# A change to a kernel

A Trainium2 kernel in raw Bass for eight cores. Each change is traced through the code before it is run; then its result is given, and at the end why.

## The inputs

From the reference program:

~~~python
kernel_name = 'mk_decoder_preln_d1_seqx_r4_e43b97'
~~~

The reference program's inputs, by name, type and shape, before any split over the cores:

~~~text
x: float32 [16, 112, 512]
ctx_2048: float32 [16, 375, 512]
mask_BxS2_ik0: int32 [16, 375]
L0_attn_Wq: float32 [512, 512]
L0_attn_Wk: float32 [512, 512]
L0_attn_Wv: float32 [512, 512]
L0_attn_Wo: float32 [512, 512]
L0_attn_Wdown: float32 [32, 32]
L0_attn_Wup: float32 [32, 32]
L0_xattn_Wq: float32 [512, 512]
L0_xattn_bq: float32 [512]
L0_xattn_Wk: float32 [512, 512]
L0_xattn_bk: float32 [512]
L0_xattn_Wv: float32 [512, 512]
L0_xattn_bv: float32 [512]
L0_xattn_Wo: float32 [512, 512]
L0_xattn_bo: float32 [512]
L0_xattn_ln_gamma: float32 [512]
L0_xattn_ln_beta: float32 [512]
L0_xattn_residual_scale: float32 []
L0_ffn_W1: float32 [2048, 512]
L0_ffn_W2: float32 [512, 2048]
L0_ffn_W3: float32 [2048, 512]
~~~

## The kernel

This version passes the check below. Parts that the changes do not touch are left out, as marked.

~~~python
import math
from contextlib import ExitStack
import concourse.bass as bass
from concourse import mybir
F32 = mybir.dt.float32
F32R = mybir.dt.float32r
I32 = mybir.dt.int32
ALU = mybir.AluOpType
ACT = mybir.ActivationFunctionType
AX_X = mybir.AxisListType.X
CORES = 8
B, T, D = 16, 112, 512
NB = B // CORES
S = 375
H, DH = 16, 32
F = 2048
P = 128
KC = D // P
HQ = P // DH
PT = NB * T
QT = HQ * T
KT = 3
KP = S // KT
SE = S + 1
EPS = 1e-5
SCALE = float(DH) ** -0.5
CLIP = 50.0
TOP, BOTTOM = math.exp(CLIP), math.exp(-CLIP)
HC = 256
CHUNKS = F // HC
FT = F // P
HSCALE = float(F) ** -0.5
W2T = 4
PIECES = FT // W2T
UNITS = NB * HQ
TILES = NB * KT
HALF = CHUNKS // 2
WORK = [(0, c, None) for c in range(HALF)] + [(None, c, t) for c in range(HALF, CHUNKS) for t in range(2)] + [(1, c, None) for c in range(HALF)]
DONE = [(0, c) for c in range(HALF)] + [(None, c) for c in range(HALF, CHUNKS)] + [(1, c) for c in range(HALF)]
TURNS = [p for p, piece in enumerate(WORK) if piece[2] is None]
LEVELS = [(2, 0, 0), (2, 0, 1), (4, 0, 0), (2, None, 2), (2, None, 3), (4, None, 1), (8, 0, 0), (2, 1, 0), (2, 1, 1), (4, 1, 0), (8, 1, 0)]
QUADS = (0, 2, 1, 3)
SLOT = {"wk": 7, "wv": 1, "ctx0": 2, "xk": 3, "ctx1": 4, "wo": 6, "xv": 5, "xo": 0, "f0": 1, "f1": 3, "f2": 6, "f3": 2, "f4": 7, "f5": 4,
        "f6": 5, "f7": 0, "g0": 7, "g1": 4, "g2": 5, "g3": 0}
SPLITS = list(SLOT)
SLOTS = 8
FREE = {"xq": (("k_ready", 2),), "xo": (("q_ready", 2),), "f0": (("v_ready", 2),), "f1": (("ck_ready", 8),), "f2": (("y1_ready", 2),),
        "f3": (("cv_ready", 3),), "f4": (("cq_ready", 2),), "f5": (("cv_ready", 6),), "f6": (("cv_ready", 6),),
        "f7": (("y2_ready", 2),), "g0": (("rows_ready", HALF + 2),), "g1": (("rows_ready", HALF + 4),),
        "g2": (("rows_ready", HALF + 6),), "g3": (("rows_ready", HALF + 8),)}
LATE_HI = {2: (("f5", 0),), 3: (("f5", 1),), 4: (("f6", 0),), 5: (("f6", 1),), 6: (("f7", 0), ("f7", 1)), 7: (("g0", 0),), 8: (("g0", 1),),
           9: (("g1", 0),), 10: (("g1", 1),), 11: (("g2", 0),), 12: (("g2", 1),), 13: (("g3", 0),), 14: (("g3", 1),)}
LATE_LO = {3: (("f5", 0), ("f5", 1)), 4: (("f6", 0),), 5: (("f6", 1),), 6: (("f7", 0), ("f7", 1)), 7: (("g0", 0),), 8: (("g0", 1),),
           9: (("g1", 0),), 10: (("g1", 1),), 11: (("g2", 0),), 12: (("g2", 1),)}
ROW_PARTS = ("wo",)
WARM = (15, 1, 3)
def split_count(name, half):
    return 2 * SPLITS.index(name) + half + 1
def level_count(width, j, n):
    return 2 * LEVELS.index((width, j, n)) + 2
def tokens(j):
    return slice(0, PT) if j is None else slice(j * T, (j + 1) * T)
def f32(ap):
    return ap.bitcast(F32)
def three_pass(pe, out, w, m, start, stop, **kind):
    pe.matmul(out, w[0], m[0], start=start, stop=False, **kind)
    pe.matmul(out, w[0], m[1], start=False, stop=False, **kind)
    return pe.matmul(out, w[1], m[0], start=False, stop=stop, **kind)
def both(pair, *index):
    return [part[index] for part in pair]
SEMS = ("zeroed padded ones_done consts_done ident_in diag_in blocks_done had_in small_in wide_in bo_in "
        "stats_done aggr_done veps_done rstd_done xn_done xt_ready x32_done wq_hi wq_lo xt_hi_done xt_lo_done "
        "folds_ready folds_done split_hi split_lo "
        "k_ready ks_done q_ready qraw_done qf_ready qs_done v_ready v_done "
        "ck_ready ck_done cv_ready cv_done "
        "sc_ready mx_done sub_done exp_done sum_done rtotal_done norm_done pt_ready pt_done av_ready oraw_done "
        "of_ready ot_hi_done ot_lo_done y1_ready x1_done "
        "cq_ready q2_done cs_ready clip_done cexp_done cav_ready "
        "rz_done on_done bo_done cot_hi cot_lo y2_ready ystats_done yaggr_done ysc_step yg_done xb_done x2_done "
        "mask_step rs_step gamma_done rows_ready rsilu_done rhf_done turned ht_done hd_ready odd_done near_step "
        "fly_step hid_hi_done hid_lo_done y3_ready out_ready out_done").split()
def build(nc, dram):
    with ExitStack() as scope:
        home = {}
        cursor = [nc.sbuf_base]
        def sb(name, shape, dt=F32):
            home[name] = -(-cursor[0] // 32) * 32
            cursor[0] = home[name] + 4 * math.prod(shape[1:])
            return nc.alloc_sbuf_tensor_at(name, shape, dt, offset=home[name])
        def over(name, first, at, shape, dt=F32):
            return nc.alloc_sbuf_tensor_at(name, shape, dt, offset=home[first] + 4 * at)
        def sem(name):
            return scope.enter_context(nc.semaphore(name))
        s = {n: sem(n) for n in SEMS}
        x_in = [sem(f"x_in_{j}") for j in range(NB)]
        arrived = {(n, h): sem(f"in_{n}_{h}") for n in SPLITS + ["xq"] for h in range(2)}
        wq_in = [sem(f"in_wq_{c}") for c in range(KC)]
        slots = [[sb(f"slot{n}_{part}", [P, KC * D], F32R) for part in ("hi", "lo")] for n in range(SLOTS)]
        raw = [over(f"raw{n}", f"slot{n}_lo", 0, [P, KC * D]) for n in range(SLOTS)]
        xq = raw[7][:].rearrange("p (c d) -> p c d", c=KC)
        x = sb("x", [T, NB, D])
        xn = sb("xn", [T, NB, D])
        xt = [sb(f"xt_{part}", [P, KC, PT], F32R) for part in ("hi", "lo")]
        ident = sb("ident", [P, P])
        had = sb("had", [P, P])
        fold_q, fold_v = sb("fold_q", [P, P]), sb("fold_v", [P, P])
        gamma, beta = sb("gamma", [T, D]), sb("beta", [T, D])
        bv = sb("bv", [KP, D])
        ones = sb("ones", [KP, T])
        eps, minus_half = sb("eps", [P, NB]), sb("minus_half", [P, NB])
        bq, bk = sb("bq", [P, KC]), sb("bk", [P, KC])
        mask, maskf, bound = sb("mask", [KP, TILES], I32), sb("maskf", [KP, TILES]), sb("bound", [KP, TILES])
        rs, rs2 = sb("rs", [P, 1]), sb("rs2", [P, 1])
        st, mv = sb("st", [T, NB, 6]), sb("mv", [T, NB, 2])
        veps, rstd = sb("veps", [T, NB]), sb("rstd", [T, NB])
        yst, ymv, ysc = sb("yst", [T, NB, 6]), sb("ymv", [T, NB, 2]), sb("ysc", [T, NB, 2])
        mx = sb("mx", [T, 2, KC])
        total, rtotal = sb("total", [T, 2, KC]), sb("rtotal", [T, 2, KC])
        blocks = sb("blocks", [DH, 2, DH])
        fence, fence_act = sb("fence", [1, 1]), sb("fence_act", [1, 1])
        stage = sb("stage", [P, 13888])
        k2 = stage[:, 0:NB * KC * SE].rearrange("p (j c s) -> p j c s", j=NB, c=KC)
        v2 = stage[0:KP, 3008:3008 + TILES * D].rearrange("p (j k d) -> p j k d", j=NB, k=KT)
        x32 = stage[:, 6080:6080 + KC * PT].rearrange("p (c n) -> p c n", c=KC)
        q2 = stage[:, 6976:6976 + KC * PT].rearrange("p (c n) -> p c n", c=KC)
        oraw = stage[:, 6976:6976 + NB * QT].rearrange("p (j n) -> p j n", j=NB)
        ks, qs, qraw = (stage[:, at:at + KC * PT].rearrange("p (c n) -> p c n", c=KC) for at in (7872, 8768, 9664))
        e = stage[0:T, 9664:9664 + 4 * QT].rearrange("t (b c q) -> t b c q", b=4, c=KC)
        e2 = stage[0:KP, 7872:7872 + 2 * HQ * QT].rearrange("p (b h n) -> p b h n", b=2, h=HQ)
        pt = stage[0:T, 11456:11456 + 2 * QT].rearrange("t (b n) -> t b n", b=2)
        down_bd, up_bd = stage[:, 11456:11456 + P], stage[:, 11456 + P:11456 + 2 * P]
        v = stage[0:T, 12352:12352 + NB * D].rearrange("t (j d) -> t j d", j=NB)
        rz = stage[:, 12352:12352 + 2 * PT].rearrange("p (b h t) -> p b h t", b=2, h=2)
        on = stage[:, 12800:12800 + 2 * PT].rearrange("p (b h t) -> p b h t", b=2, h=2)
        bo = stage[0:T, 13376:13376 + D]
        fly = [stage[:, n * FT * PT:(n + 1) * FT * PT].rearrange("p (f t) -> p f t", f=FT) for n in range(2)]
        hid = [over("hid_hi", "stage", 2 * FT * PT, [P, FT, PT], F32R), over("hid_lo", "stage", FT * PT, [P, FT, PT], F32R)]
        rows_h = stage[0:T, 10752:10752 + 2 * HC].rearrange("t (i n) -> t i n", n=HC)
        gs = stage[0:T, 11264:11264 + 2 * HC].rearrange("t (b n) -> t b n", b=2)
        gc = stage[:, 11264:11264 + 2 * HC].rearrange("p (b n) -> p b n", b=2)[:, :, 0:PT]
        ht = stage[:, 11776:11776 + 2 * PT].rearrange("p (b n) -> p b n", b=2)
        bank = [scope.enter_context(nc.psum_tensor(f"bank{n}", [P, 512], F32)) for n in range(8)]
        def out_bank(j, pair):
            return bank[4 + 2 * j + pair]
        def weight(name):
            return [part[:].rearrange("p (c d) -> p c d", c=KC) for part in slots[SLOT[name]]]
        def context(n):
            return [part[:, 0:KC * SE].rearrange("p (c s) -> p c s", c=KC) for part in slots[SLOT[f"ctx{n}"]]]
        def chunk(c):
            return [part[:].rearrange("p (two c d) -> p c two d", two=2, c=KC) for part in slots[SLOT[f"f{c}"]]]
        def halves(name, half):
            src = raw[SLOT[name]]
            if name[:3] == "ctx":
                r = slice(2 * half, 2 * half + 2)
                return [a[:, 0:KC * SE].rearrange("p (c s) -> p c s", c=KC)[:, r, 0:S] for a in [src] + slots[SLOT[name]]]
            r = slice(half * KC * D // 2, (half + 1) * KC * D // 2)
            return [a[:, r] for a in [src] + slots[SLOT[name]]]
        block = scope.enter_context(nc.Block())
        @block.sync
        def _(sp):
            def load(name, parts=range(2)):
                for sem_name, value in FREE.get(name, ()):
                    sp.wait_ge(s[sem_name], value)
                for half in parts:
                    if name in ROW_PARTS:
                        src = dram[name].rearrange("(h r) (m n) -> r h m n", h=HQ, m=KC)
                        dst = raw[SLOT[name]][:].rearrange("p (h n) -> p h n", h=HQ)
                        two = slice(2 * half, 2 * half + 2)
                        for mt in range(KC):
                            sp.dma_start(dst[DH * mt:DH * (mt + 1), two], src[:, two, mt]).then_inc(arrived[name, half], 16)
                    elif name[:3] == "ctx":
                        src = dram[name].rearrange("p (c s) -> p c s", c=KC)[:, 2 * half:2 * half + 2]
                        sp.dma_start(halves(name, half)[0], src).then_inc(arrived[name, half], 16)
                    else:
                        n = KC * D // 2
                        dst = raw[7 if name == "xq" else SLOT[name]][:, half * n:(half + 1) * n]
                        sp.dma_start(dst, dram[name][:, half * n:(half + 1) * n]).then_inc(arrived[name, half], 16)
            for j in range(NB):
# ... lines 179 to 193 left out
            load("xv")
            sp.dma_start(bv[:], dram["bv"].to_broadcast([KP, D])).then_inc(s["wide_in"], 16)
            load("xq")
            load("xo")
# ... lines 198 to 208 left out
        def _(pool):
            inverted = [0]
            def inverse_deviation(r, j):
                inverted[0] += 1
                pool.wait_ge(s["aggr_done"], NB * r + j + 1)
                pool.tensor_tensor(veps[:, j:j + 1], mv[:, j, 1:2], eps[0:T, j:j + 1], ALU.add).then_inc(s["veps_done"], 1)
                pool.wait_ge(s["veps_done"], inverted[0])
                pool.tensor_tensor(rstd[:, j:j + 1], veps[:, j:j + 1], minus_half[0:T, j:j + 1], ALU.pow).then_inc(s["rstd_done"], 1)
            def normalise(u):
                pool.wait_ge(s["rtotal_done"], u + 1)
                pool.tensor_tensor(e[:, u % 4], e[:, u % 4], rtotal[:, u % 2].unsqueeze(2).to_broadcast([T, KC, T]),
                                   ALU.mult).then_inc(s["norm_done"], 1)
            def delta_scale(j):
                pool.wait_ge(s["yaggr_done"], j + 1)
                pool.tensor_scalar(ysc[:, j, 0:1], ymv[:, j, 1:2], rs2[0:T], EPS, ALU.mult, ALU.add).then_inc(s["ysc_step"], 1)
                pool.wait_ge(s["ysc_step"], 2 * j + 1)
                pool.tensor_tensor(ysc[:, j, 1:2], ysc[:, j, 0:1], minus_half[0:T, 0:1], ALU.pow).then_inc(s["ysc_step"], 1)
            def add_beta(j):
                pool.tensor_tensor(x[:, j], x[:, j], beta[:], ALU.add).then_inc(s["xb_done"], 1)
            pool.memset(ones[:], 1.0).then_inc(s["ones_done"], 1)
            pool.memset(down_bd, 0.0).then_inc(s["zeroed"], 1)
            pool.memset(up_bd, 0.0).then_inc(s["zeroed"], 1)
            pool.memset(eps[:], EPS).then_inc(s["consts_done"], 1)
            pool.memset(minus_half[:], -0.5).then_inc(s["consts_done"], 1)
            for n in range(NB):
                for part in context(n):
                    pool.memset(f32(part[:, :, S:SE]), 0.0).then_inc(s["padded"], 1)
            pool.wait_ge(s["consts_done"], 2)
            for j in range(NB):
                inverse_deviation(0, j)
            pool.wait_ge(s["diag_in"], 32)
            pool.wait_ge(s["zeroed"], 2)
            pool.wait_ge(s["rstd_done"], NB)
            for g in range(HQ):
                r = slice(DH * g, DH * g + DH)
                for n, dst in enumerate((down_bd, up_bd)):
                    if g or n:
                        pool.wait_ge(s["blocks_done"], 2 * g + n)
                    pool.tensor_copy(dst[r, r], blocks[:, n]).then_inc(s["blocks_done"], 1)
            for u in range(UNITS):
                normalise(u)
            pool.wait_ge(s["wide_in"], 48)
            pool.wait_ge(s["rs_step"], 2)
            pool.tensor_scalar(gamma[:], gamma[:], rs[0:T], None, ALU.mult).then_inc(s["gamma_done"], 1)
            for j in range(NB):
                inverse_deviation(1, j)
            for j in range(NB):
                pool.wait_ge(s["xn_done"], NB + j + 1)
                add_beta(j)
            for j in range(NB):
                delta_scale(j)
                inverse_deviation(2, j)
        @block.tensor
        def _(pe):
            def split_ready(name, half=None):
                pe.wait_ge(s["split_lo"], split_count(name, 1 if half is None else half))
            def multiply_ones(times):
                for _ in range(times):
                    pe.matmul(bank[4][0:T, 0:T], ones[:], ones[:], start=True, stop=True)
            def transpose_x(r, j, out):
                pe.wait_ge(s["xn_done"], NB * r + j + 1)
                for c in range(KC):
                    last = pe.transpose(out[:, c * T:(c + 1) * T], xn[:, j, c * P:(c + 1) * P], ident[0:T, 0:T])
                last.then_inc(s["xt_ready"], 1)
            def project(name, out, ready, cs=range(KC)):
                w = [part[:].rearrange("p (c d) -> p c d", c=KC) for part in slots[0 if name == "wq" else SLOT[name]]]
                for c in cs:
                    if name == "wq":
                        pe.wait_ge(s["wq_lo"], c + 1)
                    elif c % 2 == 0:
                        split_ready(name, c // 2)
                    for low in range(2):
                        if name == "wq" and c == 0:
                            pe.wait_ge(s["xt_lo_done" if low else "xt_hi_done"], NB)
                        for mt in range(KC):
                            at, m = out[mt // 2][:, mt % 2 * PT:(mt % 2 + 1) * PT], slice(mt * P, (mt + 1) * P)
                            first, done = c == 0 and low == 0 and mt % 2 == 0, c == KC - 1 and low == 1
                            last = pe.matmul(at, w[0][:, c, m], xt[low][:, c], start=first, stop=done, skip_group_check=True)
                            if not low:
                                pe.matmul(at, w[1][:, c, m], xt[0][:, c], start=False, stop=False, skip_group_check=True)
                            if done and mt % 2:
                                last.then_inc(s[ready], 1)
            def cross_query(j, out):
                for half in range(2):
                    pe.wait_ge(arrived["xq", half], 16)
                for mt in range(KC):
                    for c in range(KC):
                        last = pe.matmul(out[:, mt * T:(mt + 1) * T], xq[:, c, mt * P:(mt + 1) * P], x32[:, c, j * T:(j + 1) * T],
                                         start=c == 0, stop=c == KC - 1)
                last.then_inc(s["cq_ready"], 1)
            def rows(name, j, out):
                w = weight(name)
                for c in range(KC):
                    last = three_pass(pe, out, both(xt, slice(None), c, slice(j * T, (j + 1) * T)), both(w, slice(None), c), c == 0, c == KC - 1)
                return last
            def context_keys(n, mt):
                w, ctx, out = weight("xk"), context(n), bank[4 + mt % 2]
                for c in range(KC):
                    last = three_pass(pe, out[:, 0:SE], both(w, slice(None), c, slice(mt * P, (mt + 1) * P)),
                                      both(ctx, slice(None), c), c == 0, c == KC - 1)
                last.then_inc(s["ck_ready"], 1)
            def context_values(n, kt, out):
                w, ctx = weight("xv"), context(n)
                for c in range(KC):
                    last = three_pass(pe, out[0:KP, :], both(ctx, slice(None), c, slice(kt * KP, (kt + 1) * KP)),
                                      both(w, slice(None), c), c == 0, c == KC - 1)
                last.then_inc(s["cv_ready"], 1)
            def scores(us):
                for u in us:
                    if u >= 4:
                        pe.wait_ge(s["pt_done"], u - 3)
                for mt in range(KC):
                    for u in us:
                        j, h = u // HQ, u % HQ
                        r, tokens = slice(DH * h, DH * (h + 1)), slice(j * T, (j + 1) * T)
                        last = pe.matmul(bank[h][0:T, mt * T:(mt + 1) * T], qs[r, mt, tokens], ks[r, mt, tokens], start=True, stop=True)
                        if mt == KC - 1:
                            last.then_inc(s["sc_ready"], 1)
            def transpose_p(u):
                pe.wait_ge(s["norm_done"], u + 1)
                for mt in range(KC):
                    last = pe.transpose(bank[u % HQ][0:T, mt * T:(mt + 1) * T], e[:, u % 4, mt], ident[0:T, 0:T])
                last.then_inc(s["pt_ready"], 1)
            def attend(u):
                j, h = u // HQ, u % HQ
                pe.wait_ge(s["pt_done"], u + 1)
                for mt in range(KC):
                    head = mt * HQ + h
                    last = pe.matmul(bank[6 + j][DH * mt:DH * (mt + 1), h * T:(h + 1) * T], v[:, j, head * DH:(head + 1) * DH],
                                     pt[:, u % 2, mt * T:(mt + 1) * T], start=True, stop=True)
                last.then_inc(s["av_ready"], 1)
            def fold_outputs(j):
                pe.wait_ge(s["oraw_done"], j + 1)
                pe.matmul(bank[6 + j][:, 0:QT], fold_v[:], oraw[:, j], start=True, stop=True).then_inc(s["of_ready"], 1)
            def self_output(j, out):
                split_ready("wo")
                pe.wait_ge(s["ot_lo_done"], j + 1)
                rows("wo", j, out[0:T, :]).then_inc(s["y1_ready"], 1)
            def cross_scores(n):
                j, kt = n // KT, n % KT
                for mt in range(KC):
                    for h in range(HQ):
                        if mt == 0 and n:
                            pe.wait_ge(s["cexp_done"], HQ * (n - 1) + h + 1)
                        r = slice(DH * h, DH * (h + 1))
                        last = pe.matmul(bank[h][0:KP, mt * T:(mt + 1) * T], k2[r, j, mt, kt * KP:(kt + 1) * KP],
                                         q2[r, mt, j * T:(j + 1) * T], start=True, stop=True)
                        if mt == KC - 1:
                            last.then_inc(s["cs_ready"], 1)
            def cross_attend(n):
                j, kt = n // KT, n % KT
                first, done = kt == 0, kt == KT - 1
                for h in range(HQ):
                    pe.wait_ge(s["clip_done"], HQ * n + h + 1)
                    pe.matmul(out_bank(j, 0)[DH * h:DH * (h + 1), 0:QT], ones[:, 0:DH], e2[:, n % 2, h], start=first, stop=done)
                for mt in range(KC):
                    for h in range(HQ):
                        head = mt * HQ + h
                        last = pe.matmul(out_bank(j, 1)[DH * h:DH * (h + 1), mt * T:(mt + 1) * T], v2[:, j, kt, head * DH:(head + 1) * DH],
                                         e2[:, n % 2, h, mt * T:(mt + 1) * T], start=first and mt == 0, stop=done, skip_group_check=True)
                last.then_inc(s["cav_ready"], 1)
            def cross_output(j):
                w, out = weight("xo"), out_bank(j, 0)[0:T, :]
                split_ready("xo")
                pe.wait_ge(s["bo_done"], j + 1)
                pe.matmul(out[:, QT:D], ones[0:1, :], bo[0:1, QT:D], start=False, stop=False, skip_group_check=True)
                for c in range(KC):
                    pe.wait_ge(s["cot_lo"], 2 * j + c // 2 + 1)
                    last = three_pass(pe, out, both(xt, slice(None), c, slice(j * T, (j + 1) * T)), both(w, slice(None), c),
                                      False, c == KC - 1, skip_group_check=True)
                last.then_inc(s["y2_ready"], 1)
            def up(p, kcs):
                j, c, tile = WORK[p]
                w = chunk(c)
                if p >= 4:
                    pe.wait_ge(s["rhf_done"], p - 3)
                split_ready(f"f{c}")
                for kc in kcs:
                    if tile is None:
                        last = three_pass(pe, bank[p % 4][0:T, :].rearrange("t (two d) -> t two d", two=2),
                                          both(xt, slice(None), kc, tokens(j)), both(w, slice(None), kc), kc == 0, kc == KC - 1)
                    else:
                        for two in range(2):
                            last = three_pass(pe, bank[p % 4][:, two * PT:(two + 1) * PT],
                                              both(w, slice(None), kc, two, slice(tile * P, (tile + 1) * P)), both(xt, slice(None), kc),
                                              kc == 0 and two == 0, kc == KC - 1, skip_group_check=True)
                if kcs[-1] == KC - 1:
                    last.then_inc(s["rows_ready"], 1)
            def near_read(q):
                if q >= 2:
                    pe.wait_ge(s["near_step"], 2 * (q - 1))
            def turn(p):
                q = DONE.index(WORK[p][0:2])
                pe.wait_ge(s["rhf_done"], p + 1)
                near_read(q)
                for t in range(2):
                    last = pe.transpose(bank[4 + q % 2][:, t * T:(t + 1) * T], rows_h[:, p % 2, t * P:(t + 1) * P], ident[0:T, 0:T])
                last.then_inc(s["turned"], 1)
            def hadamard(p):
                j, c, tile = WORK[p]
                q = DONE.index((j, c))
                if tile is None:
                    pe.wait_ge(s["ht_done"], TURNS.index(p) + 1)
                else:
                    pe.wait_ge(s["rhf_done"], p + 1)
                    near_read(q)
                half = 1 if tile is None else tile
                pe.matmul(bank[4 + q % 2][:, half * PT:(half + 1) * PT], had[:], ht[:, p % 2], start=True, stop=True).then_inc(s["hd_ready"], 1)
            def down(j, quad, out, parts=range(4), d=slice(0, D), alone=False):
                pe.wait_ge(s["hid_lo_done"], KC * j + QUADS.index(quad) + 1)
                for f in (4 * quad + part for part in parts):
                    group, t = f // 8, f % 8
                    name = f"g{t // 2}"
                    split_ready(name, group)
                    at = group * 2 * D + t % 2 * D
                    last = three_pass(pe, out[0:T, d], both(hid, slice(None), f, slice(j * T, (j + 1) * T)),
                                      [part[:, at + d.start:at + d.stop] for part in slots[SLOT[name]]], f == 0 or alone and f % 4 == 0, f == FT - 1,
                                      skip_group_check=True)
                if quad == QUADS[-1]:
                    last.then_inc(s["y3_ready"], 1)
# ... lines 429 to 434 left out
            project("wq", (bank[2], bank[3]), "q_ready")
            pe.wait_ge(s["blocks_done"], 2 * HQ)
            pe.matmul(bank[5][:, 0:P], down_bd, down_bd, start=True, stop=True)
            pe.matmul(bank[5][:, P:2 * P], down_bd, up_bd, start=True, stop=True).then_inc(s["folds_ready"], 1)
            project("wk", (bank[0], bank[1]), "k_ready", range(2))
            pe.wait_ge(s["folds_done"], 2)
            for half in range(2):
                pe.wait_ge(s["qraw_done"], half + 1)
                pe.matmul(bank[6 + half][:, 0:2 * PT], fold_q[:], qraw[:, 2 * half:2 * half + 2].rearrange("p c n -> p (c n)"),
                          start=True, stop=True).then_inc(s["qf_ready"], 1)
            project("wk", (bank[0], bank[1]), "k_ready", range(2, KC))
            split_ready("wv")
            rows("wv", 0, bank[4][0:T, :]).then_inc(s["v_ready"], 1)
            pe.wait_ge(s["ks_done"], 2)
            pe.wait_ge(s["qs_done"], 2)
            scores(range(HQ))
            rows("wv", 1, bank[5][0:T, :]).then_inc(s["v_ready"], 1)
            pe.wait_ge(s["padded"], 2 * NB)
# ... lines 453 to 457 left out
            for u in range(UNITS):
# ... lines 459 to 463 left out
                if u < 6:
                    pe.wait_ge(s["ck_done"], u + 1)
                    context_keys((u + 2) // KC, (u + 2) % KC)
                else:
                    pe.wait_ge(*((s["ck_done"], 8) if u == 6 else (s["x1_done"], 1)))
                    context_values(0, u - 6, bank[5 - u % 2])
                attend(u)
# ... lines 471 to 485 left out
            pe.wait_ge(s["pt_done"], UNITS)
            pe.wait_ge(s["q2_done"], 1)
            cross_scores(0)
            context_values(1, 0, bank[7])
# ... lines 490 to 501 left out
            context_values(1, 2, bank[7])
            pe.wait_ge(s["q2_done"], 2)
            cross_scores(3)
            cross_output(0)
# ... lines 506 to 509 left out
            cross_attend(4)
            transpose_x(2, 0, out_bank(0, 1))
            cross_attend(5)
            pe.wait_ge(s["cexp_done"], HQ * TILES)
            pe.wait_ge(s["xt_lo_done"], 3)
            pe.wait_ge(s["had_in"], 16)
            for p in range(len(WORK)):
# ... lines 517 to 519 left out
                if p == 2:
                    turn(1)
                    hadamard(0)
                elif p >= 2 and p - 1 in TURNS:
                    turn(p - 1)
                elif p >= 2:
                    hadamard(p - 1)
                if p == HALF - 1:
                    transpose_x(2, 1, out_bank(1, 1))
                up(p, range(2, KC))
                if p == 1:
                    cross_output(1)
                    turn(0)
                if p >= 2 and p - 1 in TURNS:
                    hadamard(p - 1)
            last = len(WORK) - 1
# ... lines 536 to 543 left out
            down(1, QUADS[-1], bank[7], d=slice(0, HC))
            down(1, QUADS[-1], bank[4], d=slice(HC, D), alone=True)
        @block.scalar
        def _(act):
            def split_hi(name, half):
                src, hi, _ = halves(name, half)
                act.wait_ge(arrived[name, half], 16 * KC if name in ROW_PARTS else 16)
                act.activation(hi, src, ACT.Copy).then_inc(s["split_hi"], 1)
            def own_x_hi(j):
                act.wait_ge(s["xt_ready"], j + 1)
                act.activation(xt[0][:, :, j * T:(j + 1) * T], bank[6 + j][:, 0:QT].rearrange("p (c t) -> p c t", c=KC),
                               ACT.Copy).then_inc(s["xt_hi_done"], 1)
            def query_weight_hi(c):
                act.wait_ge(wq_in[c], 16)
                act.activation(slots[0][0][:, c * D:(c + 1) * D], raw[0][:, c * D:(c + 1) * D], ACT.Copy).then_inc(s["wq_hi"], 1)
            def raw_queries(half):
                act.wait_ge(s["q_ready"], half + 1)
                act.activation(qraw[:, 2 * half:2 * half + 2].rearrange("p c n -> p (c n)"), bank[2 + half][:, 0:2 * PT],
                               ACT.Copy).then_inc(s["qraw_done"], 1)
            def own_keys(half):
                act.wait_ge(s["k_ready"], half + 1)
                act.activation(ks[:, 2 * half:2 * half + 2].rearrange("p c n -> p (c n)"), bank[half][:, 0:2 * PT],
                               ACT.Copy).then_inc(s["ks_done"], 1)
            def own_queries(half):
                act.wait_ge(s["qf_ready"], half + 1)
                act.activation(qs[:, 2 * half:2 * half + 2].rearrange("p c n -> p (c n)"), bank[6 + half][:, 0:2 * PT],
                               ACT.Copy).then_inc(s["qs_done"], 1)
            def own_values(j):
                act.wait_ge(s["v_ready"], j + 1)
                act.activation(v[:, j], bank[4 + j][0:T, :], ACT.Copy).then_inc(s["v_done"], 1)
            def context_keys(i):
                n, mt = i // KC, i % KC
                act.wait_ge(s["ck_ready"], i + 1)
                act.activation(k2[:, n, mt], bank[4 + mt % 2][:, 0:SE], ACT.Identity, bias=bk[:, mt:mt + 1]).then_inc(s["ck_done"], 1)
            def exp(u):
                act.wait_ge(s["sub_done"], u + 1)
                act.activation(e[:, u % 4], e[:, u % 4], ACT.Exp, scale=SCALE).then_inc(s["exp_done"], 1)
            def pt_copy(u):
                act.wait_ge(s["pt_ready"], u + 1)
                if u >= 2:
                    act.wait_ge(s["av_ready"], u - 1)
                act.activation(pt[:, u % 2], bank[u % HQ][0:T, 0:QT], ACT.Copy).then_inc(s["pt_done"], 1)
            def outputs_raw(j):
                act.wait_ge(s["av_ready"], HQ * j + HQ)
                act.activation(oraw[:, j], bank[6 + j][:, 0:QT], ACT.Copy).then_inc(s["oraw_done"], 1)
            def outputs_hi(j):
                act.wait_ge(s["of_ready"], j + 1)
                act.activation(xt[0][:, :, j * T:(j + 1) * T], bank[6 + j][:, 0:QT].rearrange("p (c t) -> p c t", c=KC),
                               ACT.Copy).then_inc(s["ot_hi_done"], 1)
            def rows_turned(j):
                act.wait_ge(s["xt_ready"], NB + j + 1)
                act.activation(x32[:, :, j * T:(j + 1) * T], bank[6][:, 0:QT].rearrange("p (c t) -> p c t", c=KC),
                               ACT.Copy).then_inc(s["x32_done"], 1)
            def cross_query(j, src):
                act.wait_ge(s["cq_ready"], j + 1)
                for mt in range(KC):
                    last = act.activation(q2[:, mt, j * T:(j + 1) * T], src[:, mt * T:(mt + 1) * T], ACT.Identity, bias=bq[:, mt:mt + 1])
                last.then_inc(s["q2_done"], 1)
            def cross_exp(n):
                if n >= 2:
                    act.wait_ge(s["cav_ready"], n - 1)
                for h in range(HQ):
                    act.wait_ge(s["cs_ready"], HQ * n + h + 1)
                    act.activation(e2[:, n % 2, h], bank[h][0:KP, 0:QT], ACT.Exp, scale=SCALE).then_inc(s["cexp_done"], 1)
            def cross_out_hi(j, p):
                act.wait_ge(s["on_done"], 2 * j + p + 1)
                act.activation(xt[0][:, 2 * p:2 * p + 2, j * T:(j + 1) * T], on[:, p], ACT.Copy).then_inc(s["cot_hi"], 1)
            def output_bias(j):
                if j == 0:
                    act.wait_ge(s["bo_in"], 16)
                act.wait_ge(s["rz_done"], 2 * j + 2)
                act.activation(out_bank(j, 0)[0:T, 0:QT], bo[:, 0:QT], ACT.Copy).then_inc(s["bo_done"], 1)
            def x_hi(j):
                act.wait_ge(s["xt_ready"], 2 * NB + j + 1)
                act.activation(xt[0][:, :, j * T:(j + 1) * T], out_bank(j, 1)[:, 0:QT].rearrange("p (c t) -> p c t", c=KC),
                               ACT.Copy).then_inc(s["xt_hi_done"], 1)
            def gate(p):
                tile = WORK[p][2]
                act.wait_ge(s["rows_ready"], p + 1)
                if p >= 2:
                    act.wait_ge(s["rhf_done"], p - 1)
                out, src = (gs[:, p % 2], bank[p % 4][0:T, 0:HC]) if tile is None else (gc[:, p % 2], bank[p % 4][:, 0:PT])
                act.activation(out, src, ACT.Silu).then_inc(s["rsilu_done"], 1)
            def turned(p):
                q = DONE.index(WORK[p][0:2])
                act.wait_ge(s["turned"], TURNS.index(p) + 1)
                if p >= 2:
                    act.wait_ge(s["hd_ready"], p - 1)
                act.activation(ht[:, p % 2], bank[4 + q % 2][:, 0:PT], ACT.Copy).then_inc(s["ht_done"], 1)
            def odd(p):
                j, c, tile = WORK[p]
                q = DONE.index((j, c))
                src = bank[4 + q % 2][:, PT + T:2 * PT] if tile is None else bank[4 + q % 2][:, PT:2 * PT]
                act.wait_ge(s["hd_ready"], p + 1)
                act.activation(fly[1][:, 2 * c + 1, tokens(j)], src, ACT.Copy).then_inc(s["odd_done"], 1)
            def hidden_hi(j, parts=range(4)):
                act.wait_ge(s["fly_step"], level_count(8, j, 0))
                for quad in (QUADS[i] for i in parts):
                    part = slice(4 * quad, 4 * quad + 4), slice(j * T, (j + 1) * T)
                    act.activation(hid[0][:, part[0], part[1]], fly[1][:, part[0], part[1]], ACT.Copy).then_inc(s["hid_hi_done"], 1)
# ... lines 644 to 646 left out
            act.wait_ge(s["ones_done"], 1)
            act.activation(fence_act[:], ones[0:1, 0:1], ACT.Exp)
            own_x_hi(0)
            query_weight_hi(0)
# ... lines 651 to 722 left out
            x_hi(0)
            act.activation(fence_act[:], ones[0:1, 0:1], ACT.Silu)
            split_hi("f4", 0)
            cross_out_hi(1, 0)
# ... lines 727 to 729 left out
            for p in range(len(WORK)):
                if p >= 2 and p - 1 in TURNS:
                    turned(p - 1)
                if p == HALF - 1:
# ... lines 734 to 736 left out
                if p == 2:
                    odd(0)
                if p >= 2 and WORK[p - 1][2] == 1:
                    odd(p - 1)
                gate(p)
                if p == 1:
                    turned(0)
                if p >= 2 and p - 1 in TURNS:
                    odd(p - 1)
                if p == 14:
# ... lines 747 to 753 left out
        def _(dve):
            def split_lo(name, half):
                src, hi, lo = halves(name, half)
                dve.wait_ge(s["split_hi"], split_count(name, half))
                dve.tensor_tensor(lo, src, f32(hi), ALU.subtract).then_inc(s["split_lo"], 1)
            def statistics(r, j):
                n = NB * r + j
                dve.bn_stats(st[:, j], x[:, j]).then_inc(s["stats_done"], 1)
                dve.wait_ge(s["stats_done"], n + 1)
                dve.memset(fence[:], 0.0)
                dve.bn_aggr(mv[:, j], st[:, j]).then_inc(s["aggr_done"], 1)
            def apply(r, j):
                dve.wait_ge(s["rstd_done"], NB * r + j + 1)
                dve.tensor_scalar(xn[:, j], x[:, j], mv[:, j, 0:1], rstd[:, j:j + 1], ALU.subtract, ALU.mult).then_inc(s["xn_done"], 1)
            def own_x_lo(j):
                dve.wait_ge(s["xt_hi_done"], j + 1)
                dve.tensor_tensor(xt[1][:, :, j * T:(j + 1) * T], bank[6 + j][:, 0:QT].rearrange("p (c t) -> p c t", c=KC),
                                  f32(xt[0][:, :, j * T:(j + 1) * T]), ALU.subtract).then_inc(s["xt_lo_done"], 1)
            def query_weight_lo(c):
                dve.wait_ge(s["wq_hi"], c + 1)
                dve.tensor_tensor(slots[0][1][:, c * D:(c + 1) * D], raw[0][:, c * D:(c + 1) * D], f32(slots[0][0][:, c * D:(c + 1) * D]),
                                  ALU.subtract).then_inc(s["wq_lo"], 1)
            def x_lo(j):
                dve.wait_ge(s["xt_hi_done"], NB + j + 1)
                dve.tensor_tensor(xt[1][:, :, j * T:(j + 1) * T], out_bank(j, 1)[:, 0:QT].rearrange("p (c t) -> p c t", c=KC),
                                  f32(xt[0][:, :, j * T:(j + 1) * T]), ALU.subtract).then_inc(s["xt_lo_done"], 1)
            def context_values(i, src):
                dve.wait_ge(s["cv_ready"], i + 1)
                dve.tensor_tensor(v2[:, i // KT, i % KT], src[0:KP, :], bv[:], ALU.add).then_inc(s["cv_done"], 1)
            def from_maximum(u):
                scores = bank[u % HQ][0:T, 0:QT].rearrange("t (c k) -> t c k", c=KC)
                dve.wait_ge(s["sc_ready"], u + 1)
                dve.reduce_max(mx[:, u % 2], scores, AX_X).then_inc(s["mx_done"], 1)
                dve.wait_ge(s["mx_done"], u + 1)
                if u >= 4:
                    dve.wait_ge(s["pt_ready"], u - 3)
                dve.tensor_tensor(e[:, u % 4], scores, mx[:, u % 2].unsqueeze(2).to_broadcast([T, KC, T]), ALU.subtract).then_inc(s["sub_done"], 1)
            def invert_total(u):
                dve.wait_ge(s["exp_done"], u + 1)
                dve.reduce_sum(total[:, u % 2], e[:, u % 4], AX_X).then_inc(s["sum_done"], 1)
                dve.wait_ge(s["sum_done"], u + 1)
                if u >= 2:
                    dve.wait_ge(s["norm_done"], u - 1)
                dve.reciprocal(rtotal[:, u % 2], total[:, u % 2]).then_inc(s["rtotal_done"], 1)
            def outputs_lo(j):
                dve.wait_ge(s["ot_hi_done"], j + 1)
                dve.tensor_tensor(xt[1][:, :, j * T:(j + 1) * T], bank[6 + j][:, 0:QT].rearrange("p (c t) -> p c t", c=KC),
                                  f32(xt[0][:, :, j * T:(j + 1) * T]), ALU.subtract).then_inc(s["ot_lo_done"], 1)
            def add_self(j, src):
                dve.wait_ge(s["y1_ready"], j + 1)
                dve.tensor_tensor(x[:, j], src[0:T, :], x[:, j], ALU.add).then_inc(s["x1_done"], 1)
                dve.wait_ge(s["x1_done"], j + 1)
            def clip(n):
                for h in range(HQ):
                    dve.wait_ge(s["cexp_done"], HQ * n + h + 1)
                    dve.tensor_scalar(e2[:, n % 2, h], e2[:, n % 2, h], bound[:, n:n + 1], BOTTOM,
                                      ALU.min, ALU.max).then_inc(s["clip_done"], 1)
            def cross_out(j, p):
                dve.wait_ge(s["cav_ready"], KT * (j + 1))
                total, values = (out_bank(j, i)[:, 2 * p * T:2 * (p + 1) * T].rearrange("p (h t) -> p h t", h=2) for i in range(2))
                dve.reciprocal(rz[:, p], total).then_inc(s["rz_done"], 1)
                dve.wait_ge(s["rz_done"], 2 * j + p + 1)
                dve.tensor_tensor(on[:, p], values, rz[:, p], ALU.mult).then_inc(s["on_done"], 1)
            def cross_out_lo(j, p):
                dve.wait_ge(s["cot_hi"], 2 * j + p + 1)
                part = slice(2 * p, 2 * p + 2), slice(j * T, (j + 1) * T)
                dve.tensor_tensor(xt[1][:, part[0], part[1]], on[:, p], f32(xt[0][:, part[0], part[1]]), ALU.subtract).then_inc(s["cot_lo"], 1)
            def delta_statistics(j):
                dve.wait_ge(s["y2_ready"], j + 1)
                dve.bn_stats(yst[:, j], out_bank(j, 0)[0:T, :]).then_inc(s["ystats_done"], 1)
                dve.wait_ge(s["ystats_done"], j + 1)
                dve.memset(fence[:], 0.0)
                dve.bn_aggr(ymv[:, j], yst[:, j]).then_inc(s["yaggr_done"], 1)
            def delta_gamma(j):
                dve.wait_ge(s["yaggr_done"], j + 1)
                dve.wait_ge(s["xt_ready"], NB + j + 1)
                dve.wait_ge(s["gamma_done"], 1)
                dve.memset(fence[:], 0.0)
                dve.scalar_tensor_tensor(out=xn[:, j], in0=out_bank(j, 0)[0:T, :], scalar=ymv[:, j, 0:1], in1=gamma[:],
                                         op0=ALU.subtract, op1=ALU.mult).then_inc(s["yg_done"], 1)
            def add_delta(j):
                dve.wait_ge(s["ysc_step"], 2 * j + 2)
                dve.wait_ge(s["yg_done"], j + 1)
                dve.wait_ge(s["xb_done"], j + 1)
                dve.memset(fence[:], 0.0)
                dve.scalar_tensor_tensor(out=x[:, j], in0=xn[:, j], scalar=ysc[:, j, 1:2], in1=x[:, j],
                                         op0=ALU.mult, op1=ALU.add).then_inc(s["x2_done"], 1)
                dve.wait_ge(s["x2_done"], j + 1)
            def hidden(p):
                tile = WORK[p][2]
                dve.wait_ge(s["rsilu_done"], p + 1)
                if tile is None:
                    if TURNS.index(p) >= 2:
                        dve.wait_ge(s["turned"], TURNS.index(p) - 1)
                    out, src, gates = rows_h[:, p % 2], bank[p % 4][0:T, HC:2 * HC], gs[:, p % 2]
                else:
                    dve.wait_ge(s["hd_ready"], p - 1)
                    out, src, gates = ht[:, p % 2], bank[p % 4][:, PT:2 * PT], gc[:, p % 2]
                dve.scalar_tensor_tensor(out=out, in0=src, scalar=HSCALE, in1=gates, op0=ALU.mult, op1=ALU.mult).then_inc(s["rhf_done"], 1)
            def near(q):
                j, c = DONE[q]
                even = bank[4 + q % 2][:, 0:PT] if j is None else bank[4 + q % 2][:, PT:PT + T]
                odd = fly[1][:, 2 * c + 1, tokens(j)]
                dve.wait_ge(s["odd_done"], q + 1)
                dve.tensor_tensor(fly[0][:, 2 * c, tokens(j)], even, odd, ALU.add).then_inc(s["near_step"], 1)
                dve.tensor_tensor(fly[0][:, 2 * c + 1, tokens(j)], even, odd, ALU.subtract).then_inc(s["near_step"], 1)
            def level(width, j, n):
                before = LEVELS.index((width, j, n))
                f = slice(2 * width * n, 2 * width * (n + 1))
                src, dst = (fly[i][:, f, tokens(j)].rearrange("p (two s) t -> p two s t", two=2) for i in ((0, 1) if width != 4 else (1, 0)))
                if width == 2:
                    dve.wait_ge(s["near_step"], 2 * DONE.index((j, 2 * n + 1)) + 2)
                if before:
                    dve.wait_ge(s["fly_step"], 2 * before)
                dve.tensor_tensor(dst[:, 0], src[:, 0], src[:, 1], ALU.add).then_inc(s["fly_step"], 1)
                dve.tensor_tensor(dst[:, 1], src[:, 0], src[:, 1], ALU.subtract).then_inc(s["fly_step"], 1)
            def flies(q):
                near(q)
                j, c = DONE[q]
                if c % 2:
                    level(2, j, c // 2)
                if c % 4 == 3 and j is not None:
                    level(4, j, c // 4)
            def hidden_lo(j, parts=range(4)):
                for i in parts:
                    quad = QUADS[i]
                    part = slice(4 * quad, 4 * quad + 4), slice(j * T, (j + 1) * T)
                    dve.wait_ge(s["hid_hi_done"], KC * j + i + 1)
                    dve.tensor_tensor(hid[1][:, part[0], part[1]], fly[1][:, part[0], part[1]], f32(hid[0][:, part[0], part[1]]),
                                      ALU.subtract).then_inc(s["hid_lo_done"], 1)
            def add_ffn(j, src, count, d):
                dve.wait_ge(s["y3_ready"], count)
                dve.tensor_tensor(x[:, j, d], src[0:T, d], x[:, j, d], ALU.add).then_inc(s["out_ready"], 1)
            for j in range(NB):
                dve.wait_ge(x_in[j], 16)
# ... lines 889 to 935 left out
            dve.wait_ge(s["mask_step"], 2)
            dve.tensor_scalar(bound[:], bound[:], BOTTOM, None, ALU.add).then_inc(s["mask_step"], 1)
            dve.tensor_scalar(rs[:], rs[:], 0.0, 0.3, ALU.max, ALU.min).then_inc(s["rs_step"], 1)
            dve.wait_ge(s["rs_step"], 1)
# ... lines 940 to 1024 left out
    def stationary(w):
        return w.T.reshape(KC, P, D).transpose(1, 0, 2).reshape(P, KC * D)
    def column(v):
        return v.reshape(KC, P).T
    def hidden(w):
        return w.T.reshape(KC, P, CHUNKS, HC).transpose(2, 1, 0, 3).reshape(CHUNKS, P, KC * HC)
# ... lines 1031 to 1049 left out
    for core in range(CORES):
# ... lines 1051 to 1056 left out
def kernel(**inputs):
    import numpy as np
    import concourse.bacc as bacc
    from concourse.bass_utils import run_bass_kernel_spmd
    nc = bacc.Bacc("TRN2", target_bir_lowering=False, num_devices=1)
    cores = layouts({n: np.asarray(a) for n, a in inputs.items()})
    dram = {n[3:]: nc.dram_tensor(n, a.shape, mybir.dt.from_np(a.dtype), kind="ExternalInput").ap() for n, a in cores[0].items()}
    dram["out"] = nc.dram_tensor("out", (NB, T, D), F32, kind="ExternalOutput").ap()
    build(nc, dram)
    r = run_bass_kernel_spmd(nc, cores, core_ids=list(range(CORES)))
    return np.concatenate([r.results[c]["out"] for c in range(CORES)], axis=0)
~~~

## The check

Each version is built for the chip and then run in the instruction-level simulator with its race detector on. The run must end, and the outputs must be finite and agree with the reference within bounds. A version can fail by a data race, a semaphore race, a deadlock, NaN or inf, wrong values, a read of memory that it has not written, or a refusal by the build. The simulator fills memory that was never written with NaN and refuses most reads of bytes that still belong to an earlier tile.

## Change 1, to the kernel above

~~~diff
--- before.py
+++ after.py
@@ -75,7 +75,7 @@
         "ck_ready ck_done cv_ready cv_done "
         "sc_ready mx_done sub_done exp_done sum_done rtotal_done norm_done pt_ready pt_done av_ready oraw_done "
         "of_ready ot_hi_done ot_lo_done y1_ready x1_done "
-        "cq_ready q2_done cs_ready clip_done cexp_done cav_ready "
+        "cq_ready q2_done cs_ready clip_done pair_done cexp_done cav_ready "
         "rz_done on_done bo_done cot_hi cot_lo y2_ready ystats_done yaggr_done ysc_step yg_done xb_done x2_done "
         "mask_step rs_step gamma_done rows_ready rsilu_done rhf_done turned ht_done hd_ready odd_done near_step "
         "fly_step hid_hi_done hid_lo_done y3_ready out_ready out_done").split()
@@ -127,6 +127,7 @@
         ks, qs, qraw = (stage[:, at:at + KC * PT].rearrange("p (c n) -> p c n", c=KC) for at in (7872, 8768, 9664))
         e = stage[0:T, 9664:9664 + 4 * QT].rearrange("t (b c q) -> t b c q", b=4, c=KC)
         e2 = stage[0:KP, 7872:7872 + 2 * HQ * QT].rearrange("p (b h n) -> p b h n", b=2, h=HQ)
+        pair = stage[0:KP, 9664:9664 + HQ * QT].rearrange("p (h n) -> p h n", h=HQ)
         pt = stage[0:T, 11456:11456 + 2 * QT].rearrange("t (b n) -> t b n", b=2)
         down_bd, up_bd = stage[:, 11456:11456 + P], stage[:, 11456 + P:11456 + 2 * P]
         v = stage[0:T, 12352:12352 + NB * D].rearrange("t (j d) -> t j d", j=NB)
@@ -255,6 +256,9 @@
             for j in range(NB):
                 pool.wait_ge(s["xn_done"], NB + j + 1)
                 add_beta(j)
+            for h in range(HQ):
+                pool.wait_ge(s["clip_done"], HQ + h + 1)
+                pool.tensor_tensor(pair[:, h], e2[:, 0, h], e2[:, 1, h], ALU.add).then_inc(s["pair_done"], 1)
             for j in range(NB):
                 delta_scale(j)
                 inverse_deviation(2, j)
@@ -358,14 +362,28 @@
             def cross_attend(n):
                 j, kt = n // KT, n % KT
                 first, done = kt == 0, kt == KT - 1
-                for h in range(HQ):
-                    pe.wait_ge(s["clip_done"], HQ * n + h + 1)
-                    pe.matmul(out_bank(j, 0)[DH * h:DH * (h + 1), 0:QT], ones[:, 0:DH], e2[:, n % 2, h], start=first, stop=done)
-                for mt in range(KC):
+                def heads():
+                    for mt in range(KC):
+                        for h in range(HQ):
+                            if mt == 0:
+                                pe.wait_ge(s["clip_done"], HQ * n + h + 1)
+                            head = mt * HQ + h
+                            last = pe.matmul(out_bank(j, 1)[DH * h:DH * (h + 1), mt * T:(mt + 1) * T], v2[:, j, kt, head * DH:(head + 1) * DH],
+                                             e2[:, n % 2, h, mt * T:(mt + 1) * T], start=first and mt == 0, stop=done, skip_group_check=True)
+                    return last
+                if j == 0:
+                    last = heads()
+                    if done:
+                        pe.wait_ge(s["pair_done"], HQ)
+                        for terms in (pair, e2[:, n % 2]):
+                            for h in range(HQ):
+                                last = pe.matmul(out_bank(j, 0)[DH * h:DH * (h + 1), 0:QT], ones[:, 0:DH], terms[:, h],
+                                                 start=terms is pair, stop=terms is not pair)
+                else:
                     for h in range(HQ):
-                        head = mt * HQ + h
-                        last = pe.matmul(out_bank(j, 1)[DH * h:DH * (h + 1), mt * T:(mt + 1) * T], v2[:, j, kt, head * DH:(head + 1) * DH],
-                                         e2[:, n % 2, h, mt * T:(mt + 1) * T], start=first and mt == 0, stop=done, skip_group_check=True)
+                        pe.wait_ge(s["clip_done"], HQ * n + h + 1)
+                        pe.matmul(out_bank(j, 0)[DH * h:DH * (h + 1), 0:QT], ones[:, 0:DH], e2[:, n % 2, h], start=first, stop=done)
+                    last = heads()
                 last.then_inc(s["cav_ready"], 1)
             def cross_output(j):
                 w, out = weight("xo"), out_bank(j, 0)[0:T, :]
@@ -604,6 +622,8 @@
                     act.wait_ge(s["cav_ready"], n - 1)
                 for h in range(HQ):
                     act.wait_ge(s["cs_ready"], HQ * n + h + 1)
+                    if n in (2, 3):
+                        act.wait_ge(s["pair_done"], h + 1)
                     act.activation(e2[:, n % 2, h], bank[h][0:KP, 0:QT], ACT.Exp, scale=SCALE).then_inc(s["cexp_done"], 1)
             def cross_out_hi(j, p):
                 act.wait_ge(s["on_done"], 2 * j + p + 1)
~~~

### Trace

1. Hunks in order.
 - SEMS gains `pair_done`.
 - `pair` is a view of `stage[0:KP, 9664:...]`, shaped [KP, HQ, QT].
 - Pool gains four `tensor_tensor` adds over `e2[:, 0, h]` and `e2[:, 1, h]` into `pair[:, h]`. Each waits on `clip_done` and increments `pair_done`.
 - `cross_attend` is split. For j == 0 the value matmuls run at each n, while the ones-matmuls into `out_bank(0, 0)` run only at n = 2, over `pair` and then `e2[:, 0]`. For j == 1 the old order stays.
 - Scalar `cross_exp` adds a wait on `pair_done` for n = 2 and 3.

2. Arithmetic of the totals. For j = 0 the old code summed ones times e2 over n = 0, 1, 2. The new code sums ones times (e2 of tile 0 plus tile 1), then ones times e2 of tile 2, which sits in `e2[:, 2 % 2]`, buffer 0. The start flag is `terms is pair` and the stop flag is the other pass. In terms of PSUM, the four heads write disjoint 32-partition quadrants of bank 4. The Trainium skill's PSUM page puts the zero region at bank × written quadrants, so the four starts do not clear one another. The algebra holds if the operands hold the right bytes.

3. Where does `pair` lie? QT = HQ*T = 4*112 = 448. HQ*QT = 1792, so `pair` covers columns 9664 to 11456 of partitions 0 to 124. `e2` starts at 7872 with 2*HQ*QT = 3584 columns, so it ends at 11456. Buffer 0 is 7872 to 9664 and buffer 1 is 9664 to 11456. Thus `pair[:, h]` and `e2[:, 1, h]` are the same bytes: the Pool add is in place over the odd buffer. The view `e` also covers 9664 to 11456 (4*QT = 1792), but its normalisation precedes the cross phase: PE waits `s["pt_done"], UNITS` before `cross_scores(0)`.

4. Is the in-place add legal and fed with written data? Both inputs and the output are SBUF on partitions 0 to 124 in fp32, and each output element is written over its own input. For h = 0 Pool waits `clip_done` ≥ HQ + 0 + 1 = 5, and for h = 3 it waits ≥ 8. `clip` increments in order: values 1 to 4 for tile 0 and 5 to 8 for tile 1. So both operands are clipped before the read. No unwritten read arises here.

5. Who else reads `e2[:, 1, h]` for tile 1? `cross_attend(1)` does, in `heads()`: the moving operand is `e2[:, n % 2, h, mt * T:(mt + 1) * T]` with n = 1, for every mt from 0 to 3 and h from 0 to 3. Its waits are `clip_done` ≥ HQ * 1 + h + 1, namely 5, 6, 7, 8, taken at mt = 0 only. Those are the same values that release the four Pool adds. Question: does anything hold the Pool write until PE has read? Pool's printed waits before the add are `xn_done` in the preceding loop and `clip_done`. No `cav_ready` wait stands there. `cav_ready` reaches 2 only at the last matmul of `cross_attend(1)`, and Pool never consults it.

6. Walk the collision. DVE brings `clip_done` to 5. PE may issue the matmul for mt = 0, h = 0 on columns 0 to 112 of `e2[:, 1, 0]`, and Pool may issue the add over all 448 columns of the same head. The matmuls for mt = 1, 2, 3 on head 0 come after PE's waits for 6, 7 and 8, so Pool's write of head 0 can land before them. PE then multiplies values by tile 0 + tile 1 probabilities. The engines run their own streams and synchronise only through semaphores, as the Trainium skill's architecture overview says, so this write-after-read has no order on any schedule.

7. Could an indirect order exist through the chain leading to the Pool add? `clip(1)` waits `cexp_done`, `cross_exp(1)` waits `cs_ready`, and `cs_ready` comes from `cross_scores(1)`, which PE can complete without `cross_attend(1)`. PE's `cross_attend(1)` itself waits for `clip(1)`, so it cannot precede it. The `xn_done` wait concerns values up to 4; these come from `apply(1, j)`, which depends on `rstd_done`. No release of Pool can follow from the last reads of `cross_attend(1)` unless `apply(1, 1)` does. The order of calls on DVE is partly left out, but `apply` waits nothing from `cav_ready`. The race stands.

8. The readers of `pair` itself. `cross_attend(2)` reads `pair[:, h]` after `pair_done` ≥ 4. Next `cross_exp(3)` writes `e2[:, 1, h]`, the same bytes. Its waits are `cav_ready` ≥ n - 1 = 2, `cs_ready`, and `pair_done` ≥ h + 1. `cav_ready` = 2 means that `cross_attend(1)` is done; the reads of `pair` finish with the third increment. The printed excerpt shows `cross_scores(3)` issued ahead of `cross_output(0)`, with the place of `cross_attend(2)` left out, so `cs_ready` may or may not cover this. This second hazard is possible only.

9. Buffer 0. `cross_exp(2)` overwrites `e2[:, 0, h]` after `cav_ready` ≥ 1 and `pair_done` ≥ h + 1. The first covers PE's reads in `cross_attend(0)` and the second covers Pool's read. That place is closed.

10. Does the new wait close a cycle? Exp(2) waits Pool, Pool waits `clip(1)`, `clip(1)` waits exp(1), and exp(1) needs only its scores. Pool's earlier `add_beta` wait needs `xn_done` 4. Where `apply(1, 1)` stands among the DVE calls is left out, so no cycle is shown.

11. `pair_done` has one incrementing engine, rising 1 to 4, and every wait is a ≥ on that count. No semaphore ambiguity follows.

12. Weighing. The Pool add over `e2[:, 1, h]` against the `cross_attend(1)` matmul reads is unordered on every schedule. Wrong sums would be its consequence, but with the race detector on the unordered pair itself should be reported first. The `cross_exp(3)` hazard is second. The forecast is a data race.

Verdict before the run: it fails with a data race (chance of passing: 3 in 100).

### Result

The version failed with a data race.

~~~text
RaceCondition: Single-core race (core 0)
READ(stage_107) without proper synchronization with prior op WRITE(stage_107) which is Pool instruction #42, but this READ is only synchronized with Pool instructions through #39.
Prior Instruction I-278 :  PL TensorTensor wait:S[clip_done]>=5 out=[dt.float32@stage_107_set+9664:[[13888, 125], [1, 448]]] in=[dt.float32@stage_107_set+7872:[[13888, 125], [1, 448]], dt.float32@stage_107_set+9664:[[13888, 125], [1, 448]]] op=AluOpType.add  update:S[pair_done]++1
Current Instruction I-904 :  PE Matmult wait:S[clip_done]>=5 out=[dt.float32@bank5_set:[[512, 32], [1, 112]]] in=[dt.float32@stage_107_set+9664:[[13888, 125], [1, 112]], dt.float32@stage_107_set+3520:[[13888, 125], [1, 32]]] start_tensor_calc=False stop_tensor_calc=False tile_size=(128, 32) tile_position=(0, 0) 
~~~

## Trying a fix

Steps 5 and 6 found this: Pool #42 (I-278) and PE's I-904 both wait for clip_done>=5, and both touch column 9664. The Pool adds need the completion of cross_attend(1)'s reads, cav_ready 2, because the stage has no spare 1792 columns for pair.

~~~diff
--- before.py
+++ after.py
@@ -257,4 +257,5 @@
                 pool.wait_ge(s["xn_done"], NB + j + 1)
                 add_beta(j)
+            pool.wait_ge(s["cav_ready"], 2)
             for h in range(HQ):
                 pool.wait_ge(s["clip_done"], HQ + h + 1)
~~~

With cav_ready at 2, all sixteen reads of tile 1 precede the in-place adds. cross_output(0), right after cross_scores(3), needs cav_ready 3, so cross_attend(2) precedes cross_scores(3), whose cs_ready guards cross_exp(3)'s write. The new risk is a deadlock: cross_exp(2) now waits through pair_done for cross_attend(1), which must not need scalar or vector work placed behind tile 2. The left-out call orders likely allow this. Chance of passing: 82 in 100.

The patched version passed the check.

The run confirms that `cav_ready` ≥ 2 cures the race without a deadlock, which the forecast had guessed from left-out call orders; the version was not run on a chip. It gives up overlap of the adds and `cross_exp(2)` with `cross_attend(1)`. "the stage has no spare 1792 columns" is false: `pt` and `v`, dead after `attend(7)`, span 11456 to 13376, 1920 columns, another place for `pair`.

## Why change 1 failed

The rule, from the message, is that a read and a write of the same bytes need an ordering; a shared release on `clip_done` gives none.

In the original kernel nothing rewrote buffer 1 between `clip(1)` and the reads of `cross_attend(1)`. The next writer, `cross_exp(3)`, waits `cav_ready` ≥ 2.

A chip would be exposed too: the Trainium skill's architecture overview says engines synchronise only through semaphores (not run).

The trace in hindsight. Steps 3, 5 and 6 decided it, and the message bears them out.

Step 5's "Pool's printed waits before the add" is incomplete: `rs_step`, `wide_in` and `aggr_done`, among others, also precede it.

Step 8's "may or may not cover this" is false. `cross_output(0)` needs `bo_done`, hence `rz_done` ≥ 2 and `cav_ready` ≥ 3, so `cross_attend(2)` must precede it on PE. Nothing is omitted between `cross_scores(3)` and `cross_output(0)`, so it also precedes `cross_scores(3)`. Matmuls complete in program order, so `cs_ready` covers the `pair` reads. The patched version keeps `pair` over buffer 1 and adds no wait there, and it passed. Step 12's "The `cross_exp(3)` hazard is second" repeats the error: that hazard was already ordered.

Steps 7 and 10 rested partly on left-out DVE order; the message settles step 7's race, and the passing run shows no cycle even with the added Pool wait.

To carry over. When a new result is placed over a buffer that it also reads, list the buffer's other readers and check that the overwrite is ordered after their completion, directly or through a chain of waits, not merely after the semaphore that releases them all.
